# A change to a kernel

A Trainium2 kernel in raw Bass. Each change is traced through the code before it is run; then its result is given, and at the end why.

## The inputs

From the reference program:

~~~python
kernel_name = 'mk_decoder_preln_d2_seqx_r8_5ab0f9'
~~~

The reference program's inputs, by name, type and shape:

~~~text
x: float32 [2, 256, 512]
ctx_4096: float32 [2, 512, 512]
L0_attn_Wq: float32 [512, 512]
L0_attn_bq: float32 [512]
L0_attn_Wk: float32 [256, 512]
L0_attn_bk: float32 [256]
L0_attn_Wv: float32 [256, 512]
L0_attn_bv: float32 [256]
L0_xattn_x1_scale: float32 [1]
L0_xattn_x1_zp: float32 [1]
L0_xattn_x2_scale: float32 [1]
L0_xattn_x2_zp: float32 [1]
L0_ffn_W: float32 [512, 512]
L0_ffn_b: float32 [512]
L1_attn_w_qkv: float32 [1536, 512]
L1_attn_b_qkv: float32 [1536]
L1_attn_w_out: float32 [512, 512]
L1_attn_b_out: float32 [512]
L1_xattn_Wq: float32 [512, 4096]
L1_xattn_Wk: float32 [512, 1024]
L1_xattn_Wv: float32 [512, 1024]
L1_xattn_Wo: float32 [4096, 512]
L1_xattn_q_norm_w: float32 [128]
L1_xattn_k_norm_w: float32 [128]
L1_ffn_base_W: float32 [512, 512]
L1_ffn_base_b: float32 [512]
L1_ffn_router_W: float32 [15, 512]
L1_ffn_router_b: float32 [15]
L1_ffn_A: float32 [8, 16, 512]
L1_ffn_B: float32 [8, 512, 16]
L1_ffn_expert_map: int32 [15]
~~~

## The kernel

This version passes the check below. Parts that the changes do not touch are left out, as marked.

~~~python
from contextlib import ExitStack
import numpy as np
import concourse.bass as bass
from concourse import mybir
F32 = mybir.dt.float32
BF16 = mybir.dt.bfloat16
I32 = mybir.dt.int32
ALU = mybir.AluOpType
ACT = mybir.ActivationFunctionType
AX = mybir.AxisListType
P = 128
D = 512
NB = 2
SEQ = 256
T = NB * SEQ // P
C = D // P
CTX = 512
# ... lines 18 to 23 stand in the diff
XD = 128
KVH = 8
GQ = 4
KT_N = (CTX + SEQ) // P
# ... lines 28 to 35 left out
):
    ctx = ExitStack()
    def sb(name, shape, dt=F32):
        return ctx.enter_context(nc.sbuf_tensor(name, shape, dt))
    def sem(name):
        return ctx.enter_context(nc.semaphore(name))
    with ctx:
        X = sb("X", [P, T, D])
        XN = sb("XN", [P, T, D])
        XT = sb("XT", [P, C, T * P])
# ... lines 46 to 48 left out
        def shared_f32(at, n, **kw):
            return shared[:, at:at + n].rearrange("p (a b) -> p a b", **kw)
        def shared_bf16(at, n, **kw):
            return shared[:, at:at + n // 2].bitcast(BF16).rearrange("p (a b) -> p a b", **kw)
        TMP = shared_f32(0, T * D, a=T)
        G = shared_f32(2048, T * D, a=T)
# ... lines 55 to 64 left out
        XTH = XT[:, 0:2, :].bitcast(BF16).rearrange("p a (b t) -> p (a b) t", b=2)
        XTL = XT[:, 2:4, :].bitcast(BF16).rearrange("p a (b t) -> p (a b) t", b=2)
        CXTH = CXT[:, 0:2, :].bitcast(BF16).rearrange("p a (b t) -> p (a b) t", b=2)
        CXTL = CXT[:, 2:4, :].bitcast(BF16).rearrange("p a (b t) -> p (a b) t", b=2)
        ident = sb("ident", [P, P])
# ... lines 70 to 80 stand in the diff
        lnrs = sb("lnrs", [P, T])
        W0 = sb("W0", [P, 4, D])
# ... lines 83 to 110 stand in the diff
        colr = sb("colr", [1, NB, D])
# ... lines 112 to 162 left out
        pr = sb("pr", [P, T, 16])
# ... lines 164 to 169 left out
        pair = [ctx.enter_context(nc.psum_tensor(f"pair{i}", [P, 1024], F32)) for i in range(2)]
        S = [pair[0][:, 0:512], pair[0][:, 512:1024], pair[1][:, 0:512], pair[1][:, 512:1024]]
        TB = [ctx.enter_context(nc.psum_tensor(f"turn{i}", [P, 512], F32)) for i in range(2)]
        Sb, TBb = [s.bitcast(BF16) for s in S], [b[:].bitcast(BF16) for b in TB]
# ... lines 174 to 180 stand in the diff
        dve_step = sem("dve_step")
        ctx_turned, cxt_ready = sem("ctx_turned"), sem("cxt_ready")
        class Steps:
            def __init__(self, eng, s, base=0):
                self.eng, self.s, self.base, self.n = eng, s, base, 0
            def __call__(self, ins):
# ... lines 187 to 195 stand in the diff
                self.b_in = sem(f"{n}_b_in")
                self.w_turned = sem(f"{n}_w_turned")
# ... lines 198 to 302 stand in the diff
                if m >= 2:
                    pe.wait_ge(s.wt_act if m % 2 == 0 else s.wt_dve, i * (nw - nw // 2 if m % 2 == 0 else nw // 2) + m // 2)
                for c in range(C):
                    mm = nc.tensor.transpose(TB[m % 2][:, c * P:(c + 1) * P], W0[:, m, c * P:(c + 1) * P], ident[:])
                mm.then_inc(s.w_turned, 1)
# ... lines 308 to 335 stand in the diff
            sem(f"f0_{n}") for n in ("wabs", "wtotal", "wscale", "wquant", "wturned", "wqt"))
# ... lines 337 to 340 left out
            sem(f"x1_{n}") for n in ("proj", "natural", "meansq", "rms", "k_normed", "qk_turned", "qkt"))
        x_sc, x_nb, x_exp, x_p, x_pt, x_pta, x_ptv, x_pv, x_ot, x_y, x_ya, x_steps = (
            sem(f"x1_{n}") for n in ("scores", "neg_bias", "exps", "probs", "p_turned", "pt_act", "pt_dve",
                                     "pv", "ot", "y", "yadd", "steps"))
# ... lines 345 to 349 left out
        g_in, g_turned, g_wt, g_h, g_hT, g_lg, g_lgd, g_exp, g_sel, g_selturned, g_selT, g_w, g_wexp, g_y, g_oexp = (
# ... lines 351 to 358 stand in the diff
            for t in range(T):
                nc.vector.bn_stats(lnst[:, t, :], X[:, t, :]).then_inc(ln_stat, 1)
# ... lines 361 to 406 left out
        def _(sp):
            sp.dma_start(X[:], x.rearrange("b (t p) d -> p (b t) d", p=P)).then_inc(x_in, 16)
            with sp.Fori(0, 2) as i:
                sp.wait_ge(a0.w_turned, i * 4 + 1)
                wq = a0_wq.rearrange("(a i p) d -> a i p d", p=P, i=2)
                sp.dma_start(W0[:, 0, :], a0_wk.rearrange("(i p) d -> i p d", p=P)[i]).then_inc(a0.w_in, 16)
# ... lines 413 to 440 stand in the diff
            sp.wait_ge(ctx_turned, CT)
# ... lines 442 to 457 left out
            for t in range(T):
                sp.wait_ge(g_out, t + 1)
                sp.dma_start(out.rearrange("b (t p) d -> p (b t) d", p=P)[:, t], X[:, t, :]).then_inc(out_done, 16)
# ... lines 461 to 466 stand in the diff
            pool.dma_start(FW[:], f0_w.rearrange("(c p) d -> p c d", p=P)).then_inc(fw_in, 16)
            pool.dma_start(fb[:], f0_b.partition_broadcast(P)).then_inc(f0_bin, 16)
            pool.dma_start(boutb[:], a1_bout.partition_broadcast(P)).then_inc(a1_boutin, 16)
            pool.dma_start(wn[:, 0:1], x1_qn.rearrange("(p o) -> p o", o=1)).then_inc(x1_nin, 16)
# ... lines 471 to 492 stand in the diff
            pool.wait_ge(ctx_in, 16)
# ... lines 494 to 508 left out
            nc.gpsimd.tensor_scalar(WQN[:].rearrange("p c n -> p (c n)"), fwf, ROUND, None,
                                    ALU.subtract).then_inc(f0_wq, 1)
            ln_pool(pool, 2)
# ... lines 512 to 517 stand in the diff
            pool.sem_inc(x_so, 1)
            def split_weights(pair_of, src, done, i, n):
# ... lines 520 to 541 left out
        def _(pe):
# ... lines 543 to 556 stand in the diff
            pe.wait_ge(a0.o, 17)
            nc.tensor.matmul(OB[1][:, 0:1], ones[:], wab[:], start=True, stop=True).then_inc(f0_wtot, 1)
# ... lines 559 to 611 left out
            with pe.Fori(0, C) as i:
# ... lines 613 to 616 left out
                pe.wait_ge(a1.wt_dve, i + 1)
                for c in range(C):
# ... lines 619 to 625 stand in the diff
                for t in range(T):
                    mm = nc.tensor.transpose(TB[0][:, t * P:(t + 1) * P], AT[:, t, :], ident[:])
# ... lines 628 to 633 left out
            with pe.Fori(0, KVH) as i:
# ... lines 635 to 640 left out
                def turn(m, sources):
                    if m >= 2:
                        pe.wait_ge(x_trl, i * 7 + m - 1)
                    for k, src in enumerate(sources):
                        mm = nc.tensor.transpose(TB[m % 2][:, k * P:(k + 1) * P], src, ident[:])
                    mm.then_inc(x_turned, 1)
# ... lines 647 to 790 left out
        def _(act):
            def turned_weights(i, s, nw):
                k = nw - nw // 2
                for m in range(0, nw, 2):
                    act.wait_ge(s.w_turned, i * nw + m + 2)
                    nc.scalar.copy(WT[:, m].rearrange("p c f -> p (c f)"), TB[0][:]).then_inc(s.wt_act, 1)
            act.sem_inc(x_exp, 1)
# ... lines 798 to 804 stand in the diff
                nc.scalar.copy(CXTH[:, :, k * P:(k + 1) * P], TB[k % 2][:].rearrange("p (c n) -> p c n", c=C)
# ... lines 806 to 815 left out
            for c in range(C):
                act.wait_ge(f0_turned, c + 1)
                nc.scalar.copy(XQT[:, c, :], Sb[c][:, 0:512]).then_inc(f0_xqt, 1)
            for t in range(T):
# ... lines 820 to 828 stand in the diff
            with act.Fori(0, KVH) as i:
# ... lines 830 to 837 left out
                def turned_high(m):
                    act.wait_ge(x_turned, i * 7 + m + 1)
                    if m < 3:
                        nc.scalar.activation(KTH[:, m * 512:(m + 1) * 512], TB[m % 2][:], ACT.Copy,
                                             scale=wqk[:, 0:1]).then_inc(x_tr, 1)
                    else:
                        nc.scalar.copy(QTP[:, 0, m - 3, :], TB[m % 2][:]).then_inc(x_tr, 1)
                def exps(u):
# ... lines 846 to 848 left out
                    nc.scalar.activation(PX[:, u % 4, :], pair[u % 2][:, 0:KEYS], ACT.Exp, bias=xnb[:, u:u + 1],
                                         scale=cq[:, 0, u:u + 1], accum_out=xsum[:, u:u + 1]).then_inc(x_exp, 1)
# ... lines 851 to 896 left out
            for t in range(T):
                nc.scalar.activation(pr[:, t, 0:ROUTES], lg[:, t, :], ACT.Exp, bias=lmx[:, t:t + 1],
                                     accum_out=lsum[:, t:t + 1]).then_inc(g_exp, 1)
# ... lines 900 to 902 left out
# ... lines 903 to 915 stand in the diff
# ... lines 916 to 920 left out
            steps(nc.vector.tensor_scalar(qc[:, 1:2], qc[:, 0:1], qc[:, 3:4], float(D), ALU.mult, ALU.mult))
# ... lines 922 to 931 stand in the diff
                    nc.vector.tensor_copy(WT[:, m].rearrange("p c f -> p (c f)"), TB[1][:]).then_inc(s.wt_dve, 1)
            def into_x(i, a, t, done, steps, o, r):
                steps(nc.vector.tensor_tensor(osc[:].rearrange("p (h d) -> p h d", h=HG), o, r, ALU.mult))
                dve.wait_ge(a0.o, done + 1)
                dst = X[:, t, :].rearrange("p (a i f) -> p a i f", a=2, i=2)[:, a, i, :]
# ... lines 937 to 944 stand in the diff
            nc.vector.reciprocal(wsc[:, 1:2], wsc[:, 0:1]).then_inc(f0_wscale, 1)
# ... lines 946 to 951 left out
# ... lines 952 to 963 stand in the diff
            for b in range(NB):
# ... lines 965 to 988 left out
            steps(nc.vector.tensor_scalar(ascl[:], ascl[:], 127.0, None, ALU.mult))
# ... lines 990 to 1001 stand in the diff
# ... lines 1002 to 1019 left out
# ... lines 1020 to 1034 stand in the diff
                    nc.vector.tensor_tensor(X[:, t, :], X[:, t, :], S[t], ALU.add).then_inc(a1_yadd, 1)
# ... lines 1036 to 1195 left out
~~~

## The check

Each version is built for the chip and then run in the instruction-level simulator with its race detector on. The run must end, and the outputs must be finite and agree with the reference within bounds. A version can fail by a data race, a semaphore race, a deadlock, NaN or inf, wrong values, a read of memory that it has not written, or a refusal by the build. The simulator fills memory that was never written with NaN and refuses most reads of bytes that still belong to an earlier tile. The race detector takes semaphore waits and drains, with what follows from them, as order. Queue order serves between TensorE's matmuls and transposes, except in the row-tile case below; on another engine it does not order a compute instruction's write after an earlier compute instruction's read, whatever the distance. It also counts as data races, when nothing orders them, two engines on one PSUM bank and 32-partition quadrant, reads included; two matmuls from different row tiles of one tiling mode into one bank and quadrant; and two Pool instructions in which different Q7 cores both read or both write the same 16 partitions, the cores being counted from each operand's start partition. A wait on an engine's compute instruction covers its earlier compute instructions. Most reads of SBUF or PSUM bytes last written under another tensor's name are refused, padding included.

## Change 1, to the kernel above

~~~diff
--- before.py
+++ after.py
@@ -18,6 +18,8 @@
 CT = NB * CTX // P
 HD = 16
 HG = P // HD
+SCALE0 = float(1.0 / np.sqrt(np.float32(32)))
+SCALE1 = 0.25
 LN_EPS = 1e-5
 ROUND = 12582912.0
 NEG = -1.0e30
@@ -70,11 +72,9 @@
         identb = sb("identb", [P, P], BF16)
         ones = sb("ones", [P, P])
         onesb = sb("onesb", [P, 1], BF16)
-        causal = sb("causal", [P, 2 * P])
+        maskq = sb("maskq", [P, 2 * P], BF16)
+        maskk = sb("maskk", [P, 3 * P], BF16)
         neghalf = sb("neghalf", [P, 32])
-        pidx = sb("pidx", [P, 1], I32)
-        podd = sb("podd", [P, 1], I32)
-        evenodd = sb("evenodd", [P, 2])
         lnst = sb("lnst", [P, T, 6])
         lnmv = sb("lnmv", [P, T, 2])
         lnve = sb("lnve", [P, T])
@@ -83,28 +83,34 @@
         WT = sb("WT", [P, 4, C, P])
         WO = sb("WO", [P, C, P])
         WOT = sb("WOT", [P, D])
-        bqk = sb("bqk", [P, 3])
-        bvr = sb("bvr", [P, P])
+        brow = sb("brow", [P, 4 * P])
+        EXT = 64
+        KHI, KLO, QLO, ALI, MAX = 0, HD, 2 * HD, 3 * HD, 3 * HD + 3
+        ALB = sb("ALB", [P, HG, 2 * P])
+        QE = ALB[:].rearrange("p h k -> p (h k)").bitcast(BF16).rearrange("p (a t e) -> p a t e", a=2, t=T)
         KQ = sb("KQ", [P, 4 * T * P])
-        KM = KQ[:, 0:2 * T * P].rearrange("p (e t) -> p e t", e=2)
-        QT = KQ[:, 2 * T * P:].rearrange("p (a t) -> p a t", a=2)
-        VN = sb("VN", [P, T, P])
-        NS = 4
-        units = sb("units", [P, 3 * NS * 2 * P])
-        def units_at(n):
-            return units[:, n * NS * 2 * P:(n + 1) * NS * 2 * P].rearrange("p (n k) -> p n k", n=NS)
-        SS = units_at(0)
-        nmax = sb("nmax", [P, NS])
-        PR = units_at(1)
-        PRT = units_at(2)
-        rsum = sb("rsum", [P, 2, HG])
+        QR = KQ[:].bitcast(BF16).rearrange("p (g n) -> p g n", g=4)
+        KE = shared_bf16(0, T * HG * EXT, a=T)
+        KR = shared_bf16(1024, NB * 1024, a=NB)
+        NAT = shared_f32(2048, 4 * T * P, a=4)
+        VW = 2 * HD + 1
+        VX = shared_bf16(8192, T * HG * (VW + 1), a=T * HG)
+        RING = 4
+        WID = 3 * P
+        units = sb("units", [P, RING * 2 * WID])
+        PE32 = units[:].rearrange("p (r h k) -> p r h k", r=RING, h=2)
+        PEH = shared_bf16(9216, RING * 2 * WID, a=RING * 2).rearrange("p (r h) k -> p r h k", r=RING)
+        PEL = shared_bf16(9216 + RING * WID, RING * 2 * WID, a=RING * 2).rearrange("p (r h) k -> p r h k", r=RING)
+        nmax = sb("nmax", [P, 4, 2, HG])
         rinv = sb("rinv", [P, 2, HG])
         osc = sb("osc", [P, P])
+        olow = sb("olow", [P, 2, HG, HD])
         att = sb("att", [P, 2 * T * P])
         AT = att[:, 0:T * P].rearrange("p (t f) -> p t f", t=T)
         ATT = att[:, T * P:2 * T * P]
-        ALB = sb("ALB", [P, HG, 2 * P])
-        posr = sb("posr", [P, 2 * P])
+        posk = sb("posk", [P, T])
+        albf = sb("albf", [P, 1, T * HG])
+        albb = sb("albb", [P, 3, T * HG], BF16)
         qs = sb("qs", [P, 4])
         qsr = sb("qsr", [P, 2])
         qc = sb("qc", [P, 4])
@@ -174,7 +180,7 @@
         OB = [ctx.enter_context(nc.psum_tensor(f"acc{i}", [P, 512], F32)) for i in range(2)]
         x_in, ctx_in, fw_in, out_done = sem("x_in"), sem("ctx_in"), sem("fw_in"), sem("out_done")
         consts = sem("consts")
-        NCONST = 8
+        NCONST = 12
         zeroed, identb_done, qs_ready = sem("zeroed"), sem("identb_done"), sem("qscales_ready")
         ln_stat, ln_aggr, ln_var, ln_rstd, ln_norm = (sem(f"ln_{n}") for n in ("stat", "aggr", "var", "rstd", "norm"))
         ln_turned, xt_act, xt_dve = sem("ln_turned"), sem("xt_act"), sem("xt_dve")
@@ -187,9 +193,21 @@
                 self.n += 1
                 ins.then_inc(self.s, 1)
                 self.eng.wait_ge(self.s, self.base + self.n)
-        def self_units(na):
-            return [(a, b, qt, j) for a in range(na) for b in range(NB) for qt in range(2) for j in range(HG)]
-        LAG_T, LAG_V = 2, 3
+        LAG = 3
+        def self_order(na):
+            G, order, done = na * NB, [], 0
+            order += [("max", g, r) for g in range(2) for r in range(3)]
+            for g in range(G):
+                order.append(("turn", g, 0))
+                for j in range(HG // 2):
+                    order.append(("exp", g, j))
+                    if g + 2 < G and j < 3:
+                        order.append(("max", g + 2, j))
+                    if 4 * g + j >= LAG:
+                        order.append(("pv", (4 * g + j - LAG) // 4, (4 * g + j - LAG) % 4))
+            return order + [("pv", q // 4, q % 4) for q in range(4 * G - LAG, 4 * G)]
+        def fills(na):
+            return [o for o in self_order(na) if o[0] in ("max", "exp")]
         class SelfSems:
             def __init__(self, n):
                 self.w_in = sem(f"{n}_w_in")
@@ -198,105 +216,222 @@
                 self.wt_act = sem(f"{n}_wt_act")
                 self.wt_dve = sem(f"{n}_wt_dve")
                 self.proj = sem(f"{n}_proj")
-                self.qkv = sem(f"{n}_qkv")
+                self.nat = sem(f"{n}_nat")
+                self.high = sem(f"{n}_high")
+                self.low = sem(f"{n}_low")
+                self.turned = sem(f"{n}_turned")
+                self.out_act = sem(f"{n}_turned_act")
+                self.out_dve = sem(f"{n}_turned_dve")
                 self.scores = sem(f"{n}_scores")
-                self.masked = sem(f"{n}_masked")
+                self.max = sem(f"{n}_max")
+                self.msplit = sem(f"{n}_max_split")
                 self.exps = sem(f"{n}_exps")
-                self.p_turned = sem(f"{n}_p_turned")
-                self.pt = sem(f"{n}_pt")
+                self.phigh = sem(f"{n}_exp_high")
+                self.plow = sem(f"{n}_exp_low")
                 self.pv = sem(f"{n}_pv")
                 self.o = sem(f"{n}_o")
                 self.steps = sem(f"{n}_steps")
-                self.first = sem(f"{n}_first")
         a0 = SelfSems("a0")
         a1 = SelfSems("a1")
         a1_albi, a1_turned, a1_att, a1_y, a1_yadd = (sem(f"a1_{n}") for n in ("alibi", "att_turned", "att", "y", "yadd"))
+        a1_rows = sem("a1_rows")
         a1_wot_turned, a1_wot, a1_wo_in, a1_badd = (sem(f"a1_{n}") for n in ("wot_turned", "wot", "wo_in", "b_out"))
         def self_pe(pe, i, s, na):
-            U = self_units(na)
-            n, G = len(U), len(U) // HG
-            for st in range(n + LAG_V):
-                if st < n:
-                    a, b, qt, j = U[st]
-                    if st >= NS:
-                        pe.wait_ge(s.masked, i * n + st - NS + 1)
-                    r = 32 * (j // 2)
-                    q0 = b * SEQ + qt * P
-                    nc.tensor.matmul(S[st % NS][:, 0:P * (qt + 1)], QT[r:r + 32, a, q0:q0 + P],
-                                     KM[r:r + 32, j % 2, b * SEQ:b * SEQ + P * (qt + 1)],
-                                     start=True, stop=True).then_inc(s.scores, 1)
-                u = st - LAG_T
-                if 0 <= u < n:
-                    qt = U[u][2]
-                    pe.wait_ge(s.exps, i * n + u + 1)
-                    if u >= 2:
-                        pe.wait_ge(s.pt, i * n + u - 1)
-                    for k in range(qt + 1):
-                        mm = nc.tensor.transpose(TB[u % 2][:, k * P:(k + 1) * P], PR[:, u % NS, k * P:(k + 1) * P],
-                                                 ident[:])
-                    mm.then_inc(s.p_turned, 1)
-                u = st - LAG_V
-                if 0 <= u < n:
-                    a, b, qt, j = U[u]
-                    g = u // HG
-                    if j == 0 and g >= 2:
-                        pe.wait_ge(s.o, i * G + g)
-                    pe.wait_ge(s.pt, i * n + u + 1)
-                    for k in range(qt + 1):
-                        mm = nc.tensor.matmul(OB[g % 2][:, j * HD:(j + 1) * HD], PRT[:, u % NS, k * P:(k + 1) * P],
-                                              VN[:, 2 * b + k, j * HD:(j + 1) * HD], start=(k == 0), stop=(k == qt))
+            G, F = na * NB, fills(na)
+            NT, NMAX, NEXP = 2 + 2 * G, 3 * G, 4 * G
+            def turn(m):
+                if m < 2:
+                    pe.wait_ge(s.low, i * (na + 2) + 1)
+                elif m < 2 + G:
+                    pe.wait_ge(s.low, i * (na + 2) + 2 + (m - 2) // NB)
+                else:
+                    pe.wait_ge(s.msplit, i * G + m - 1 - G)
+                if m >= 2:
+                    pe.wait_ge(s.out_act if m % 2 == 0 else s.out_dve, i * (NT // 2) + m // 2)
+                for pr in range(HG // 2):
+                    for tt in range(2):
+                        b = m % 2 if m < 2 else (m - 2) % NB
+                        e = slice(pr * 2 * EXT, (pr + 1) * 2 * EXT)
+                        src = KE[:, 2 * b + tt, e] if m < 2 else QE[:, ((m - 2) % G) // NB, 2 * b + tt, e]
+                        o = (2 * pr + tt) * P
+                        mm = nc.tensor.transpose(TBb[m % 2][:, o:o + P], src, identb[:])
+                mm.then_inc(s.turned, 1)
+            def turned_ready(m):
+                pe.wait_ge(s.out_act if m % 2 == 0 else s.out_dve, i * (NT // 2) + m // 2 + 1)
+            def bank_free(f):
+                if f >= 2:
+                    kind, g, r = F[f - 2]
+                    if kind == "max":
+                        pe.wait_ge(s.max, i * NMAX + 3 * g + r + 1)
+                    else:
+                        pe.wait_ge(s.exps, i * NEXP + 4 * g + r + 1)
+            for m in range(2 + G):
+                turn(m)
+            f = 0
+            for kind, g, r in self_order(na):
+                b = g % NB
+                if kind == "turn":
+                    turn(2 + G + g)
+                elif kind == "max":
+                    if r == 0:
+                        turned_ready(b)
+                        turned_ready(2 + g)
+                    bank_free(f)
+                    qt, w = (0, P) if r == 0 else (1, 2 * P)
+                    for half in range(2):
+                        bank, n = pair[f % 2][:, half * 512:(half + 1) * 512], 512 // w
+                        nc.tensor.matmul(bank.rearrange("p (n k) -> p n k", n=n), identb[:],
+                                         maskq[:, 2 * P - w:].unsqueeze(1).to_broadcast([P, n, w]),
+                                         start=True, stop=False)
+                        for x in range(n):
+                            h = 2 * x + half + (0 if r == 0 else 4 * (r - 1))
+                            rows, o = slice((h % 2) * EXT, (h % 2 + 1) * EXT), (h // 2) * 2 * P
+                            mm = nc.tensor.matmul(bank[:, x * w:(x + 1) * w], QR[rows, g, o + qt * P:o + (qt + 1) * P],
+                                                  KR[rows, b, o:o + w], start=False, stop=(x == n - 1))
+                    mm.then_inc(s.scores, 1)
+                    f += 1
+                elif kind == "exp":
+                    if r == 0:
+                        turned_ready(2 + G + g)
+                    bank_free(f)
+                    for hh in range(2):
+                        bank, o, rows = pair[f % 2][:, hh * 512:hh * 512 + WID], r * 2 * P, slice(hh * EXT, (hh + 1) * EXT)
+                        nc.tensor.matmul(bank, identb[:], maskk[:], start=True, stop=False)
+                        nc.tensor.matmul(bank[:, 0:2 * P], KR[rows, b, o:o + P], QR[rows, g, o:o + 2 * P],
+                                         start=False, stop=False)
+                        mm = nc.tensor.matmul(bank[:, 2 * P:3 * P], KR[rows, b, o + P:o + 2 * P],
+                                              QR[rows, g, o + P:o + 2 * P], start=False, stop=True)
+                    mm.then_inc(s.scores, 1)
+                    f += 1
+                else:
+                    q = 4 * g + r
+                    if r == 0:
+                        pe.wait_ge(s.o, 2 * (i * G + g) + 1)
+                    pe.wait_ge(s.plow, i * NEXP + q + 1)
+                    for hh in range(2):
+                        h = 2 * r + hh
+                        for qt in range(2):
+                            out = OB[qt][:, h * VW:(h + 1) * VW]
+                            for kt in range(qt + 1):
+                                o = (qt + kt) * P
+                                v = VX[:, (2 * b + kt) * HG + h, 0:VW]
+                                nc.tensor.matmul(out, PEH[:, q % RING, hh, o:o + P], v, start=(kt == 0), stop=False)
+                                mm = nc.tensor.matmul(out, PEL[:, q % RING, hh, o:o + P], v, start=False,
+                                                      stop=(kt == qt))
                     mm.then_inc(s.pv, 1)
-        def self_act(act, i, s, na):
-            U = self_units(na)
-            n, G = len(U), len(U) // HG
-            for u, (a, b, qt, j) in enumerate(U):
-                w = P * (qt + 1)
-                act.wait_ge(s.masked, i * n + u + 1)
-                if u >= NS:
-                    act.wait_ge(s.p_turned, i * n + u - NS + 1)
-                if j == 0 and u // HG >= 2:
-                    act.wait_ge(s.o, i * G + u // HG)
-                nc.scalar.activation(PR[:, u % NS, 0:w], SS[:, u % NS, 0:w], ACT.Exp, bias=nmax[:, u % NS:u % NS + 1],
-                                     scale=-1.0, accum_out=rsum[:, (u // HG) % 2, j:j + 1]).then_inc(s.exps, 1)
-        def self_dve(dve, i, s, na, bias_of, finish):
-            U = self_units(na)
-            n, G = len(U), len(U) // HG
-            per = 2 if s is a0 else 1
-            steps = Steps(dve, s.steps, i * G * per)
-            dsteps = Steps(dve, s.first, i * LAG_T)
-            for st in range(n + LAG_V):
-                u = st - LAG_T
-                if st < n:
-                    dve.wait_ge(s.scores, i * n + st + 1)
-                    if st >= NS:
-                        dve.wait_ge(s.exps, i * n + st - NS + 1)
-                if 0 <= u < n:
-                    w = P * (U[u][2] + 1)
-                    dve.wait_ge(s.p_turned, i * n + u + 1)
-                    if u >= NS:
-                        dve.wait_ge(s.pv, i * n + u - NS + 1)
-                    nc.vector.tensor_copy(PRT[:, u % NS, 0:w], TB[u % 2][:, 0:w]).then_inc(s.pt, 1)
-                if st < n:
-                    a, b, qt, j = U[st]
-                    w = P * (qt + 1)
-                    bias, ns = bias_of(j)[:, 2 * P - w:2 * P], nmax[:, st % NS:st % NS + 1]
-                    if st < LAG_T:
-                        dsteps(nc.vector.scalar_tensor_tensor(out=SS[:, st % NS, 0:w], in0=S[st % NS][:, 0:w],
-                                                              scalar=-1.0, in1=bias, op0=ALU.mult, op1=ALU.subtract))
-                        nc.vector.tensor_reduce(ns, SS[:, st % NS, 0:w], AX.X, ALU.min).then_inc(s.masked, 1)
-                    else:
-                        nc.vector.tensor_tensor_reduce(
-                            out=SS[:, st % NS, 0:w], in0=S[st % NS][:, 0:w], in1=bias, scale=-1.0, scalar=3.0e38,
-                            op0=ALU.add, op1=ALU.min, accum_out=ns).then_inc(s.masked, 1)
-                u = st - LAG_V
-                if 0 <= u < n and U[u][3] == HG - 1:
-                    a, b, qt, j = U[u]
-                    g = u // HG
-                    dve.wait_ge(s.pv, i * n + u + 1)
-                    steps(nc.vector.reciprocal(rinv[:, g % 2, :], rsum[:, g % 2, :]))
-                    finish(i, a, 2 * b + qt, i * G + g, steps,
-                           OB[g % 2][:, 0:P].rearrange("p (h d) -> p h d", h=HG),
-                           rinv[:, g % 2, :].unsqueeze(2).to_broadcast([P, HG, HD])).then_inc(s.o, 1)
+        def heads(x):
+            return x.rearrange("p (n d) -> p n d", d=HD)
+        def rows_of(x, at, step=1):
+            return x.rearrange("p t (h e d) -> p (t h) e d", h=HG, d=HD)[:, :, at // HD:at // HD + step + 1:step, :]
+        def self_act(act, i, s, na, scale):
+            G = na * NB
+            NT, NEXP = 2 + 2 * G, 4 * G
+            def turned_out(m):
+                if m % 2 == 0:
+                    act.wait_ge(s.turned, i * NT + m + 1)
+                    dst = KR[:, m, :] if m < 2 else QR[:, (m - 2) % G, :]
+                    nc.scalar.copy(dst, TBb[m % 2]).then_inc(s.out_act, 1)
+            def high(q):
+                act.wait_ge(s.exps, i * NEXP + q + 1)
+                if q >= RING:
+                    act.wait_ge(s.pv, i * NEXP + q - RING + 1)
+                nc.scalar.copy(PEH[:, q % RING], PE32[:, q % RING]).then_inc(s.phigh, 1)
+            act.wait_ge(s.nat, 2 * i + 3)
+            nc.scalar.copy(rows_of(KE, 0, 2), heads(NAT[:, 0]).unsqueeze(2).to_broadcast([P, T * HG, 2, HD])
+                           ).then_inc(s.high, 1)
+            for a in range(na):
+                nc.scalar.activation(rows_of(QE[:, a], 0), heads(NAT[:, 2 + a]).unsqueeze(2).to_broadcast(
+                    [P, T * HG, 2, HD]), ACT.Copy, scale=scale).then_inc(s.high, 1)
+            nc.scalar.copy(VX[:, :, HD:2 * HD], heads(NAT[:, 1])).then_inc(s.high, 1)
+            for m in range(2 + G):
+                turned_out(m)
+            for kind, g, r in self_order(na):
+                q = 4 * g + r
+                if kind == "turn":
+                    turned_out(2 + G + g)
+                elif kind == "exp":
+                    f = fills(na).index((kind, g, r))
+                    act.wait_ge(s.scores, i * (3 * G + NEXP) + f + 1)
+                    if q >= RING:
+                        act.wait_ge(s.plow, i * NEXP + q - RING + 1)
+                    nc.scalar.activation(PE32[:, q % RING], pair[f % 2].rearrange("p (h k) -> p h k", h=2)[:, :, 0:WID],
+                                         ACT.Exp).then_inc(s.exps, 1)
+                    if q >= 1:
+                        high(q - 1)
+            high(4 * G - 1)
+        def self_dve(dve, i, s, na, scale, finish):
+            G, nw = na * NB, na + 2
+            NT, NMAX, NEXP = 2 + 2 * G, 3 * G, 4 * G
+            per = 4 if s is a0 else 3
+            steps = Steps(dve, s.steps, i * (1 + G + 2 * G * per))
+            def turned_out(m):
+                if m % 2 == 1:
+                    dve.wait_ge(s.turned, i * NT + m + 1)
+                    dst = KR[:, m, :] if m < 2 else QR[:, (m - 2) % G, :]
+                    nc.vector.tensor_copy(dst.bitcast(F32), TB[m % 2][:]).then_inc(s.out_dve, 1)
+            def low(q):
+                dve.wait_ge(s.phigh, i * NEXP + q + 1)
+                nc.vector.tensor_tensor(PEL[:, q % RING], PE32[:, q % RING], PEH[:, q % RING],
+                                        ALU.subtract).then_inc(s.plow, 1)
+            dve.wait_ge(s.b_in, i * 16 * nw + 16 * nw)
+            for pr in range(2):
+                dve.wait_ge(s.proj, 2 * i + pr + 1)
+                nc.vector.tensor_tensor(
+                    NAT[:, 0:nw, 2 * pr * P:2 * (pr + 1) * P].rearrange("p m (t f) -> p t m f", t=2),
+                    pair[pr].rearrange("p (t m f) -> p t m f", t=2, m=4)[:, :, 0:nw, :],
+                    brow[:, 0:nw * P].rearrange("p (m f) -> p m f", m=nw).unsqueeze(1).to_broadcast([P, 2, nw, P]),
+                    ALU.add).then_inc(s.nat, 1)
+            steps(nc.vector.memset(QE[:, 0:na].rearrange("p a t (h e) -> p (a t h) e", h=HG)[:, :, MAX:MAX + 2], 0.0))
+            dve.wait_ge(s.high, i * nw + 1)
+            nc.vector.tensor_tensor(rows_of(KE, KLO)[:, :, 0], heads(NAT[:, 0]), rows_of(KE, KHI)[:, :, 0],
+                                    ALU.subtract).then_inc(s.low, 1)
+            for a in range(na):
+                dve.wait_ge(s.high, i * nw + 2 + a)
+                nc.vector.scalar_tensor_tensor(out=rows_of(QE[:, a], QLO)[:, :, 0], in0=heads(NAT[:, 2 + a]),
+                                               scalar=scale, in1=rows_of(QE[:, a], 0)[:, :, 0], op0=ALU.mult,
+                                               op1=ALU.subtract).then_inc(s.low, 1)
+            dve.wait_ge(s.high, i * nw + nw)
+            nc.vector.tensor_tensor(VX[:, :, 0:HD], heads(NAT[:, 1]), VX[:, :, HD:2 * HD],
+                                    ALU.subtract).then_inc(s.low, 1)
+            for m in range(2 + G):
+                turned_out(m)
+            for kind, g, r in self_order(na):
+                a, b, q = g // NB, g % NB, 4 * g + r
+                if kind == "turn":
+                    turned_out(2 + G + g)
+                elif kind == "max":
+                    f = fills(na).index((kind, g, r))
+                    n, w = (HG, P) if r == 0 else (HG // 2, 2 * P)
+                    dst = nmax[:, g, 0, :] if r == 0 else nmax[:, g, 1, (r - 1) * n:r * n]
+                    dst = dst.rearrange("p (x e) -> p e x", e=2)
+                    dve.wait_ge(s.scores, i * (NMAX + NEXP) + f + 1)
+                    nc.vector.tensor_reduce(dst, pair[f % 2].rearrange("p (e x k) -> p e x k", e=2, k=w), AX.X, ALU.max,
+                                            negate=True).then_inc(s.max, 1)
+                    if r == 2:
+                        rows = QE[:, a, 2 * b:2 * b + 2].rearrange("p t (h e) -> p t h e", h=HG)
+                        dve.wait_ge(s.max, i * NMAX + 3 * g + 3)
+                        steps(nc.vector.tensor_copy(rows[:, :, :, MAX], nmax[:, g]))
+                        nc.vector.tensor_tensor(rows[:, :, :, MAX + 1], nmax[:, g], rows[:, :, :, MAX],
+                                                ALU.subtract).then_inc(s.msplit, 1)
+                elif kind == "exp":
+                    if q >= 2:
+                        if q - 2 >= RING:
+                            dve.wait_ge(s.pv, i * NEXP + q - 2 - RING + 1)
+                        low(q - 2)
+                elif kind == "pv":
+                    if q + LAG == 4 * G:
+                        for x in (4 * G - 2, 4 * G - 1):
+                            dve.wait_ge(s.pv, i * NEXP + x - RING + 1)
+                            low(x)
+                    if r == 3:
+                        dve.wait_ge(s.pv, i * NEXP + q + 1)
+                        for qt in range(2):
+                            o = OB[qt][:, 0:HG * VW].rearrange("p (h e) -> p h e", h=HG)
+                            steps(nc.vector.reciprocal(rinv[:, qt, :], o[:, :, 2 * HD]))
+                            steps(nc.vector.tensor_copy(olow[:, qt], o[:, :, 0:HD]))
+                            steps(nc.vector.tensor_tensor(olow[:, qt], o[:, :, HD:2 * HD], olow[:, qt], ALU.add))
+                            finish(i, a, 2 * b + qt, 2 * (i * G + g) + qt, steps, olow[:, qt],
+                                   rinv[:, qt, :].unsqueeze(2).to_broadcast([P, HG, HD])).then_inc(s.o, 1)
         def turn_weights(pe, i, s, nw):
             pe.wait_ge(s.w_in, i * 16 * nw + 16 * nw)
             for m in range(nw):
@@ -308,28 +443,13 @@
         def project_qkv(pe, i, s, nw):
             pe.wait_ge(s.wt_act, i * (nw - nw // 2) + (nw - nw // 2))
             pe.wait_ge(s.wt_dve, i * (nw // 2) + nw // 2)
-            for n, m in enumerate([0] + list(range(2, nw))):
+            for t in range(T):
                 for c in range(C):
-                    mm = nc.tensor.matmul(S[n], WT[:, m, c, :], XT[:, c, :], start=(c == 0), stop=(c == C - 1))
-                mm.then_inc(s.proj, 1)
-            for t in range(T):
-                for c in range(C):
-                    mm = nc.tensor.matmul(S[3][:, t * P:(t + 1) * P], XT[:, c, t * P:(t + 1) * P], WT[:, 1, c, :],
-                                          start=(c == 0), stop=(c == C - 1))
-            mm.then_inc(s.proj, 1)
-        def qkv_dve(dve, i, s, nw, scale):
-            dve.wait_ge(s.b_in, i * 16 * nw + 16 * nw)
-            dve.wait_ge(s.proj, i * nw + 1)
-            for e in range(2):
-                nc.vector.tensor_scalar(KM[:, e, :], S[0], bqk[:, 0:1], evenodd[:, e:e + 1], ALU.add,
-                                        ALU.mult).then_inc(s.qkv, 1)
-            for m in range(nw - 2):
-                dve.wait_ge(s.proj, i * nw + 2 + m)
-                nc.vector.tensor_scalar(QT[:, m, :], S[1 + m], bqk[:, 1 + m:2 + m], scale, ALU.add,
-                                        ALU.mult).then_inc(s.qkv, 1)
-            dve.wait_ge(s.proj, i * nw + nw)
-            nc.vector.tensor_tensor(VN[:], S[3].rearrange("p (t f) -> p t f", t=T),
-                                    bvr[:].unsqueeze(1).to_broadcast([P, T, P]), ALU.add).then_inc(s.qkv, 1)
+                    mm = nc.tensor.matmul(S[t][:, 0:nw * P].rearrange("p (m f) -> p m f", m=nw),
+                                          XT[:, c, t * P:(t + 1) * P], WT[:, 0:nw, c, :], start=(c == 0),
+                                          stop=(c == C - 1))
+                if t % 2 == 1:
+                    mm.then_inc(s.proj, 1)
         m0_norm, m0_turned, m0_xqt = sem("m0_quantised"), sem("m0_turned"), sem("m0_xqt")
         m0_col, m0_colr, m0_prod = sem("m0_colsum"), sem("m0_colrow"), sem("m0_product")
         f0_wabs, f0_wtot, f0_wscale, f0_wq, f0_wturned, f0_wqt = (
@@ -351,8 +471,7 @@
             sem(f"f1_{n}") for n in ("in", "turned", "wt", "h", "hT", "logits", "logits_max", "exps", "sel",
                                      "sel_turned", "selT", "w", "wexp", "y", "oexp"))
         ctx_q = sem("ctx_quantised")
-        m0_q1, m0_q2, m0_y, f0_q1, f0_q2, f0_mab, f0_x1 = (
-            sem(n) for n in ("m0_scaled", "m0_clipped", "m0_added", "f0_scaled", "f0_clipped", "f0_maxabs", "f0_added"))
+        quant, m0_y, f0_mab, f0_x1 = (sem(n) for n in ("quantiser_step", "m0_added", "f0_maxabs", "f0_added"))
         x_sq, x_ri, f1_bdone, g_out = sem("x1_squares"), sem("x1_rsum_inv"), sem("f1_bias_added"), sem("f1_out")
         block = ctx.enter_context(nc.Block())
         def ln_dve(dve, n):
@@ -413,28 +532,28 @@
                 sp.dma_start(W0[:, 1, :], a0_wv.rearrange("(i p) d -> i p d", p=P)[i]).then_inc(a0.w_in, 16)
                 for a in range(2):
                     sp.dma_start(W0[:, 2 + a, :], wq[a][i]).then_inc(a0.w_in, 16)
-                sp.wait_ge(a0.qkv, i * 5 + 1)
-                bq = a0_bq.rearrange("(a i p o) -> a i p o", p=P, i=2, o=1)
-                sp.dma_start(bqk[:, 0:1], a0_bk.rearrange("(i p o) -> i p o", p=P, o=1)[i]).then_inc(a0.b_in, 16)
+                sp.wait_ge(a0.nat, 2 * i + 1)
+                bq = a0_bq.rearrange("(a i p) -> a i p", p=P, i=2)
+                sp.dma_start(brow[:, 0:P], a0_bk.rearrange("(i p) -> i p", p=P)[i].partition_broadcast(P)
+                             ).then_inc(a0.b_in, 16)
+                sp.dma_start(brow[:, P:2 * P], a0_bv.rearrange("(i p) -> i p", p=P)[i].partition_broadcast(P)
+                             ).then_inc(a0.b_in, 16)
                 for a in range(2):
-                    sp.dma_start(bqk[:, 1 + a:2 + a], bq[a][i]).then_inc(a0.b_in, 16)
-                sp.dma_start(bvr[:], a0_bv.rearrange("(i p) -> i p", p=P)[i].partition_broadcast(P)
-                             ).then_inc(a0.b_in, 16)
+                    sp.dma_start(brow[:, (2 + a) * P:(3 + a) * P], bq[a][i].partition_broadcast(P)
+                                 ).then_inc(a0.b_in, 16)
             with sp.Fori(0, C) as i:
                 sp.wait_ge(a0.w_turned, 9)
                 sp.wait_ge(a1.w_turned, i * 3 + 1)
                 w = a1_wqkv.rearrange("(m i p) d -> m i p d", m=3, p=P)
-                bb = a1_bqkv.rearrange("(m i p o) -> m i p o", m=3, p=P, o=1)
+                bb = a1_bqkv.rearrange("(m i p) -> m i p", m=3, p=P)
                 for m, src in enumerate((1, 2, 0)):
                     sp.dma_start(W0[:, m, :], w[src][i]).then_inc(a1.w_in, 16)
                 sp.wait_ge(a1_wot_turned, i + 1)
                 sp.dma_start(WO[:], a1_wout.rearrange("(c p) (i f) -> i p c f", p=P, f=P)[i]).then_inc(a1_wo_in, 16)
-                sp.wait_ge(a0.qkv, 11)
-                sp.wait_ge(a1.qkv, i * 4 + 1)
-                sp.dma_start(bqk[:, 0:1], bb[1][i]).then_inc(a1.b_in, 16)
-                sp.dma_start(bqk[:, 1:2], bb[0][i]).then_inc(a1.b_in, 16)
-                sp.dma_start(bvr[:], a1_bqkv.rearrange("(m i p) -> m i p", m=3, p=P)[2][i].partition_broadcast(P)
-                             ).then_inc(a1.b_in, 16)
+                sp.wait_ge(a0.nat, 5)
+                sp.wait_ge(a1.nat, 2 * i + 1)
+                for m, src in enumerate((1, 2, 0)):
+                    sp.dma_start(brow[:, m * P:(m + 1) * P], bb[src][i].partition_broadcast(P)).then_inc(a1.b_in, 16)
             sp.wait_ge(a1_badd, T)
             sp.dma_start(f1b[:], f1_b.partition_broadcast(P)).then_inc(f1_base_in, 16)
             sp.wait_ge(a1_wot_turned, C + 1)
@@ -461,6 +580,8 @@
             sp.wait_ge(out_done, 16 * T)
         @block.gpsimd
         def _(pool):
+            def ones_of_rows(x, at, n):
+                return nc.gpsimd.memset(x.rearrange("p t (h e) -> p (t h) e", h=HG)[:, :, at:at + n], 1.0)
             pool.dma_start(CX[:], ctx_4096.rearrange("b (k p) d -> p (b k) d", p=P)).then_inc(ctx_in, 16)
             for n, a in enumerate((m0_s1, m0_z1, m0_s2, m0_z2)):
                 pool.dma_start(qs[:, n:n + 1], a.partition_broadcast(P)).then_inc(m0_in, 16)
@@ -471,22 +592,33 @@
             pool.dma_start(wn[:, 1:2], x1_kn.rearrange("(p o) -> p o", o=1)).then_inc(x1_nin, 16)
             pool.dma_start(rbb[:], f1_rb.partition_broadcast(P)).then_inc(f1_bin, 16)
             pool.dma_start(mapi[:], f1_map.rearrange("(p o) -> p o", o=1)).then_inc(f1_bin, 16)
+            masks = G[:, 0:2, :].rearrange("p t d -> p (t d)")[:, 0:5 * P]
             nc.gpsimd.memset(ident[:], 0.0).then_inc(zeroed, 1)
-            nc.gpsimd.memset(causal[:], 0.0).then_inc(zeroed, 1)
+            nc.gpsimd.memset(masks, 0.0).then_inc(zeroed, 1)
+            nc.gpsimd.memset(QE.rearrange("p a t e -> p (a t e)"), 0.0).then_inc(zeroed, 1)
+            nc.gpsimd.memset(KE.rearrange("p t e -> p (t e)"), 0.0).then_inc(zeroed, 1)
+            nc.gpsimd.memset(VX[:], 1.0).then_inc(consts, 1)
             nc.gpsimd.memset(neghalf[:], -0.5).then_inc(consts, 1)
             nc.gpsimd.memset(ones[:], 1.0).then_inc(consts, 1)
             nc.gpsimd.memset(onesb[:], 1.0).then_inc(consts, 1)
-            nc.gpsimd.iota(pidx[:], [[0, 1]], base=0, channel_multiplier=1).then_inc(consts, 1)
-            nc.gpsimd.iota(posr[:], [[1, 2 * P]], base=1 - SEQ, channel_multiplier=0,
+            nc.gpsimd.iota(posk[:], [[0, NB], [P, 2]], base=1 - SEQ, channel_multiplier=1,
                            allow_small_or_imprecise_dtypes=True).then_inc(consts, 1)
             nc.gpsimd.iota(expi[:], [[1, NE], [0, RANK]], base=0, channel_multiplier=0,
                            allow_small_or_imprecise_dtypes=True).then_inc(consts, 1)
-            pool.wait_ge(zeroed, 2)
+            pool.wait_ge(zeroed, 4)
+            ones_of_rows(QE.rearrange("p a t e -> p (a t) e"), ALI, 3).then_inc(consts, 1)
+            ones_of_rows(KE, MAX, 2).then_inc(consts, 1)
             nc.gpsimd.affine_select(out=ident[:], in_=ident[:], compare_op=ALU.not_equal, fill=1.0, base=0,
                                     pattern=[[-1, P]], channel_multiplier=1).then_inc(consts, 1)
-            nc.gpsimd.affine_select(out=causal[:, P:2 * P], in_=causal[:, P:2 * P], compare_op=ALU.is_ge, fill=NEG,
+            nc.gpsimd.affine_select(out=masks[:, P:2 * P], in_=masks[:, P:2 * P], compare_op=ALU.is_ge, fill=NEG,
                                     base=0, pattern=[[-1, P]], channel_multiplier=1).then_inc(consts, 1)
+            for k in (2, 4):
+                nc.gpsimd.affine_select(out=masks[:, k * P:(k + 1) * P], in_=masks[:, k * P:(k + 1) * P],
+                                        compare_op=ALU.is_ge, fill=NEG, base=0, pattern=[[1, P]],
+                                        channel_multiplier=-1).then_inc(consts, 1)
             pool.wait_ge(consts, NCONST)
+            nc.gpsimd.tensor_copy(maskq[:], masks[:, 0:2 * P]).then_inc(identb_done, 1)
+            nc.gpsimd.tensor_copy(maskk[:], masks[:, 2 * P:5 * P]).then_inc(identb_done, 1)
             nc.gpsimd.tensor_copy(identb[:], ident[:]).then_inc(identb_done, 1)
             ln_pool(pool, 0)
             tmp = CXT[:].rearrange("p c n -> p (c n)")
@@ -512,6 +644,11 @@
             pool.wait_ge(f0_ms, 1)
             nc.gpsimd.tensor_tensor(rrs[:], msq[:], neghalf[:, 0:T], ALU.pow).then_inc(f0_rms, 1)
             ln_pool(pool, 3)
+            pool.wait_ge(f0_x1, 2 * T)
+            nc.gpsimd.memset(KE.rearrange("p t e -> p (t e)"), 0.0).then_inc(zeroed, 1)
+            nc.gpsimd.memset(VX[:], 1.0).then_inc(a1_rows, 1)
+            pool.wait_ge(zeroed, 5)
+            ones_of_rows(KE, MAX, 2).then_inc(a1_rows, 1)
             ln_pool(pool, 4)
             pool.sem_inc(x_skv, 1)
             pool.sem_inc(x_sq_w, 1)
@@ -543,14 +680,13 @@
             for s in (a0.w_turned, a1.w_turned, a1_wot_turned, x_proj, x_y):
                 pe.sem_inc(s, 1)
             pe.wait_ge(consts, NCONST)
-            pe.wait_ge(identb_done, 1)
+            pe.wait_ge(identb_done, 3)
             ln_pe(pe, 0, 0)
             xt_ready(pe, 0)
             with pe.Fori(0, 2) as i:
                 pe.wait_ge(a0.o, i * 8 + 1)
                 turn_weights(pe, i, a0, 4)
                 project_qkv(pe, i, a0, 4)
-                pe.wait_ge(a0.qkv, i * 5 + 5 + 1)
                 self_pe(pe, i, a0, 2)
             pe.wait_ge(fw_in, 16)
             pe.wait_ge(f0_wabs, 1)
@@ -619,7 +755,6 @@
                     mm = nc.tensor.transpose(TB[1][:, c * P:(c + 1) * P], WO[:, c, :], ident[:])
                 mm.then_inc(a1_wot_turned, 1)
                 project_qkv(pe, i, a1, 3)
-                pe.wait_ge(a1.qkv, i * 4 + 4 + 1)
                 pe.wait_ge(a1_wot, i + 1)
                 self_pe(pe, i, a1, 1)
                 pe.wait_ge(a1.o, i * 4 + 4 + 1)
@@ -798,7 +933,7 @@
             ln_act(act, 0)
             with act.Fori(0, 2) as i:
                 turned_weights(i, a0, 4)
-                self_act(act, i, a0, 2)
+                self_act(act, i, a0, 2, SCALE0)
             act.wait_ge(ctx_q, 3)
             for k in range(CT):
                 act.wait_ge(ctx_turned, k + 1)
@@ -820,9 +955,10 @@
                 act.wait_ge(f0_y, t + 1)
                 nc.scalar.activation(G[:, t, :], TMP[:, t, :], ACT.Gelu).then_inc(f0_gelu, 1)
             ln_act(act, 1)
+            act.wait_ge(a1_rows, 2)
             with act.Fori(0, C) as i:
                 turned_weights(i, a1, 3)
-                self_act(act, i, a1, 1)
+                self_act(act, i, a1, 1, SCALE1)
                 act.wait_ge(a1_turned, i + 1)
                 nc.scalar.copy(ATT[:], TB[0][:]).then_inc(a1_att, 1)
             ln_split_act(act, 2)
@@ -903,13 +1039,10 @@
             nc.scalar.mul(wexp[:], TB[1][:], 2.0).then_inc(g_wexp, 1)
         @block.vector
         def _(dve):
-            for s in (a0.qkv, a0.o, a1.qkv, a1.o, a1_yadd, x_ya, x_sq, x_ot):
+            for s in (a0.nat, a0.o, a1.nat, a1.o, a1_yadd, x_ya, x_sq, x_ot):
                 dve.sem_inc(s, 1)
             steps = Steps(dve, dve_step)
             dve.wait_ge(consts, NCONST)
-            steps(nc.vector.tensor_scalar(podd[:], pidx[:], 4, 1, ALU.logical_shift_right, ALU.bitwise_and))
-            steps(nc.vector.tensor_copy(evenodd[:, 1:2], podd[:]))
-            steps(nc.vector.tensor_scalar(evenodd[:, 0:1], evenodd[:, 1:2], -1.0, 1.0, ALU.mult, ALU.add))
             dve.wait_ge(x_in, 16)
             ln_dve(dve, 0)
             ln_copy_dve(dve, 0)
@@ -922,10 +1055,14 @@
             steps(nc.vector.tensor_tensor(qc[:, 2:3], qs[:, 0:1], qs[:, 2:3], ALU.mult))
             dve.wait_ge(fw_in, 16)
             nc.vector.tensor_reduce(wab[:], FW[:], AX.XY, ALU.add, apply_absolute_value=True).then_inc(f0_wabs, 1)
+            alb = albf[:, 0, :].rearrange("p (t h) -> p t h", h=HG)
             for j in range(HG):
                 slope = float(np.float32(1.0) / np.power(np.float32(2.0), np.float32((j + 1) * 8.0 / 32)))
-                nc.vector.scalar_tensor_tensor(out=ALB[:, j, :], in0=posr[:], scalar=slope, in1=causal[:],
-                                               op0=ALU.mult, op1=ALU.add).then_inc(a1_albi, 1)
+                nc.vector.tensor_scalar(alb[:, :, j], posk[:], slope, None, ALU.mult).then_inc(a1_albi, 1)
+            dve.wait_ge(a1_albi, HG)
+            for part in range(3):
+                steps(nc.vector.tensor_copy(albb[:, part, :], albf[:, 0, :]))
+                steps(nc.vector.tensor_tensor(albf[:, 0, :], albf[:, 0, :], albb[:, part, :], ALU.subtract))
             def turned_weights(i, s, nw):
                 for m in range(1, nw, 2):
                     dve.wait_ge(s.w_turned, i * nw + m + 2)
@@ -937,8 +1074,7 @@
                 return nc.vector.tensor_tensor(dst, dst, osc[:], ALU.add)
             with dve.Fori(0, 2) as i:
                 turned_weights(i, a0, 4)
-                qkv_dve(dve, i, a0, 4, float(1.0 / np.sqrt(np.float32(32))))
-                self_dve(dve, i, a0, 2, lambda j: causal, into_x)
+                self_dve(dve, i, a0, 2, SCALE0, into_x)
             dve.wait_ge(a0.o, 17)
             dve.wait_ge(f0_wtot, 1)
             steps(nc.vector.tensor_scalar(wsc[:, 0:1], OB[1][:, 0:1], 1.0 / (D * D), 1e-5, ALU.mult, ALU.max))
@@ -952,12 +1088,12 @@
             dve.wait_ge(ln_norm, 2 * T)
             for t in range(T):
                 nc.vector.tensor_scalar(TMP[:, t, :], XN[:, t, :], qsr[:, 0:1], qs[:, 1:2], ALU.mult,
-                                        ALU.add).then_inc(m0_q1, 1)
-            for t in range(T):
-                dve.wait_ge(m0_q1, t + 1)
-                nc.vector.tensor_scalar(TMP[:, t, :], TMP[:, t, :], 0.0, 255.0, ALU.max, ALU.min).then_inc(m0_q2, 1)
-            for t in range(T):
-                dve.wait_ge(m0_q2, t + 1)
+                                        ALU.add).then_inc(quant, 1)
+            for t in range(T):
+                dve.wait_ge(quant, t + 1)
+                nc.vector.tensor_scalar(TMP[:, t, :], TMP[:, t, :], 0.0, 255.0, ALU.max, ALU.min).then_inc(quant, 1)
+            for t in range(T):
+                dve.wait_ge(quant, T + t + 1)
                 nc.vector.tensor_scalar(XQ[:, t, :], TMP[:, t, :], ROUND, ROUND + 128.0, ALU.add,
                                         ALU.subtract).then_inc(m0_norm, 1)
             context_low(range(CT))
@@ -990,12 +1126,12 @@
             steps(nc.vector.tensor_scalar(adq[:], amx[:], 1.0 / 127.0, wsc[:, 0:1], ALU.mult, ALU.mult))
             for t in range(T):
                 nc.vector.tensor_scalar(TMP[:, t, :], XN[:, t, :], rrs[:, t:t + 1], ascl[:, t:t + 1], ALU.mult,
-                                        ALU.mult).then_inc(f0_q1, 1)
-            for t in range(T):
-                dve.wait_ge(f0_q1, t + 1)
-                nc.vector.tensor_scalar(TMP[:, t, :], TMP[:, t, :], -128.0, 127.0, ALU.max, ALU.min).then_inc(f0_q2, 1)
-            for t in range(T):
-                dve.wait_ge(f0_q2, t + 1)
+                                        ALU.mult).then_inc(quant, 1)
+            for t in range(T):
+                dve.wait_ge(quant, 2 * T + t + 1)
+                nc.vector.tensor_scalar(TMP[:, t, :], TMP[:, t, :], -128.0, 127.0, ALU.max, ALU.min).then_inc(quant, 1)
+            for t in range(T):
+                dve.wait_ge(quant, 3 * T + t + 1)
                 nc.vector.tensor_scalar(XQ[:, t, :], TMP[:, t, :], ROUND, ROUND, ALU.add,
                                         ALU.subtract).then_inc(f0_q, 1)
             dve.wait_ge(f0_bin, 16)
@@ -1020,15 +1156,17 @@
             add_bias(boutb, a1_badd, 3)
             def into_at(i, a, t, done, steps, o, r):
                 return nc.vector.tensor_tensor(AT[:, t, :].rearrange("p (h d) -> p h d", h=HG), o, r, ALU.mult)
+            ke_rows = KE.rearrange("p t (h e) -> p (t h) e", h=HG)[:, :, ALI:ALI + 3]
+            dve.wait_ge(a1_rows, 2)
+            for part in range(3):
+                nc.vector.tensor_copy(ke_rows[:, :, part], albb[:, part, :]).then_inc(a1_albi, 1)
+            dve.wait_ge(a1_albi, HG + 3)
             with dve.Fori(0, C) as i:
                 turned_weights(i, a1, 3)
                 dve.wait_ge(a1_wot_turned, i + 2)
                 nc.vector.tensor_copy(WOT[:], TB[1][:]).then_inc(a1_wot, 1)
-                qkv_dve(dve, i, a1, 3, 0.25)
-                dve.wait_ge(a1_albi, i + HG)
-                self_dve(dve, i, a1, 1, lambda j: ALB[:, j, :], into_at)
-                dve.wait_ge(a1.masked, i * 32 + 32)
-                nc.vector.tensor_scalar(ALB[:], ALB[:], 0.25, None, ALU.mult).then_inc(a1_albi, 1)
+                self_dve(dve, i, a1, 1, SCALE1, into_at)
+                nc.vector.tensor_scalar(ke_rows, ke_rows, 0.25, None, ALU.mult).then_inc(a1_albi, 1)
                 for t in range(T):
                     dve.wait_ge(a1_y, i * T + t + 1)
                     dve.wait_ge(a1_yadd, i * T + t + 1)
~~~

### Trace

1. Hunks in order.
 - Scale constants; masks become `maskq`/`maskk` in bf16; `pidx`, `podd`, `evenodd` go.
 - `bqk`/`bvr` become `brow`. `KE`, `KR`, `NAT`, `VX`, `PEH`, `PEL` are views of `shared`; `QE` is a view of `ALB`, `QR` of `KQ`, `PE32` of `units`.
 - NCONST goes from 8 to 12. There is a new `self_order`, new semaphores, and new `self_pe`, `self_act`, `self_dve`.
 - `project_qkv` is token-major into S[0..3]. `qkv_dve` is removed.
 - The quantiser semaphores merge into `quant`. SP bias loads change, and Pool gets new constants plus a re-initialisation before a1.
 - ALiBi is now three bf16 parts inside `KE`.

2. View sizes in words. `KE` is 2048 bf16, 0..1024. `KR` is 1024..2048. `NAT` is 2048..4096. `VX` is 32*34/2=544, at 8192..8736. `PEH` is 9216..10752 and `PEL` 10752..12288. They do not overlap. The size of `shared` and most of its other tenants are left out. `QE` is 2*4*512=4096 bf16, exactly ALB's 2048 words. `QR` fills KQ, and `units` stays 3072 words. Net own-tensor growth is a few hundred bytes.

3. Is NCONST right? VX, neghalf, ones, onesb, posk and expi give 6; two `ones_of_rows` give 8; ident and the masks' P:2P give 10; k in (2,4) gives 12. `zeroed` gets 4 increments before the wait for 4. The masks live in G, which NAT overwrites; NAT needs `s.proj`, and PE first waited `identb_done` 3, after both mask copies.

4. Extended layout. KE groups 0 and 2 hold K high, group 1 K low. QE groups 0 and 1 hold Q high, group 2 Q low. The product is hi*hi + lo*hi + hi*lo. Columns 48..50 are ones in QE and ALiBi in KE (zero for a0); 51 and 52 are ones in KE and split -max in QE. `rows_of(KE, 0, 2)` slices 0:3:2, as needed.

5. Projection. For each t, N is nw*128 ≤ 512, one bank, with groups one after another. `proj` rises twice per trip, and DVE waits 2*i+pr+1. `nat` starts at 1 and gains 2 per trip: ACT waits 2i+3 and SP waits 2i+1, so `brow` is overwritten only after both previous adds. a0 ends at 5, which SP awaits. Bias DMAs number 4 and 3, matching `16 * nw`.

6. What stood behind the removed `a0.qkv` wait in PE? The first fill writes pair[0] with no `bank_free`. `turn(0)` waits `s.low` at i*(na+2)+1, incremented after both NAT adds, so DVE's reads are finished. In a1, WOT's read of TB[1] also precedes `low` on DVE, and `turn(1)` follows that wait. The a1 residual reads of S end before the next trip's `wt_dve`, awaited by `project_qkv`.

7. Turns. NT is 10 for a0 and 6 for a1, half per parity. m=2 waits out_act 5i+1; m=9 waits out_dve 5i+4. Each bf16 bank holds 8*128=1024 elements. ACT copies bf16 and DVE copies the same bytes as 512 fp32 words, with finite exponents. The second turn of g waits msplit i*G+g+1. QR's rewrite follows it, hence the max matmuls.

8. Maxima. For r=0 each half holds heads 2x+half with w=128. For r=1,2 w=256 and heads are 2x+half+4(r-1). DVE's `(x e)` destination matches. `maskq` keeps q-k ≥ 0. The mask matmul sets bits across the bank, and later ones accumulate with start=False.

9. Could row tiles collide? In max fills h%2 equals half, so a bank sees only rows 0:64 or only 64:128. Exp fills use `hh` for both bank and rows, in the same pairing. The full-height mask matmul belongs to a different tiling mode, so the named same-mode collision does not arise.

10. Exponentials. Columns 0:128 are (kt0,qt0), 128:256 (kt0,qt1), 256:384 (kt1,qt1). `maskk` is diagonal, zero, diagonal. PV reads o=(qt+kt)*P: 0, 128, 256. VW=33 gives 264 columns of OB; column 32 is the row sum. Groups in each OB bank close before the next opens, so clearing bits there, as the Trainium skill's PSUM page describes, harms none.

11. Does the order deadlock?
 - a0: exp 0 waits on turn 0, whose maxima came first. ACT issues high(q-1) at exp(q), and DVE issues low(q-2) there.
 - PE's pv(q-3) follows exp(q); low(q-3) was issued at exp(q-1).
 - At the middle q=6, ACT waits plow(2), issued at exp(4).
 - Group g ends at pv(4g+3), after exp(4g+6). PE then waits `s.o` only for the next group, starting with 1 and gaining 2 per group.
 - Tail, 4G=16: DVE does low(14) and low(15) at pv(13). high(15) waits pv(11), already issued. The cycle closes nowhere.

12. Ring reuse. PE32 slot q%4 waits plow(q-4), itself after phigh(q-4), covering both readers. PEH and PEL wait pv(q-4). At the next trip the slots are free because `nat` follows `proj`, and PE projects after all PV.

13. DVE's own hazards. The `steps` base is 1+G+2G*per, with per 4 (osc included) or 3, matching the emitted count. `rinv` and `olow` are rewritten after a `pv` wait, which PE gave only after `s.o`. `osc` is rewritten after later `steps` waits. The QE MAX memset follows DVE's wait on the last odd turn, m=9 or 5.

14. a1 initialisation. TMP and f0 data overwrite KE, so Pool waits `f0_x1` 2*T, clears KE and sets VX and MAX. ACT and DVE wait `a1_rows` 2; `zeroed` reaches 5. The increments of `f0_x1` are left out, so 2*T cannot be confirmed. DVE writes ALiBi and waits HG+3. Scaling by 0.25 per trip is exact and matches eight heads of slope step; PE's next KE read waits `low`, later on the same engine.

15. Quantiser: m0 uses t+1 and T+t+1, f0 uses 2T+t+1 and 3T+t+1, all from DVE. Semaphores grow by 10 in the two classes plus `a1_rows`, less a net 3: +8. The total against the limit cannot be formed.

16. Weighing: no printed line shows a fault. The riskiest new access is the first fill into pair[0] without a bank wait, closed by `pe.wait_ge(s.low, i * (na + 2) + 1)`. What remains is unprinted: tenants of `shared` beside concurrent context work, the `f0_x1` count and the semaphore total. The forecast is that the version passes.

Verdict before the run: it passes the check (chance of passing: 72 in 100).

### Result

The version passed the check.

## Why change 1 passed

A near version failed with a data race:

~~~text
PsumBankConflict: PSUM bank conflict (core 0): PE WRITE(pair0) and the earlier PE WRITE(pair0) both use PSUM bank 0, partitions 0-31, and nothing orders them: the earlier instruction is PE instruction #98 and engine PE is only synchronized with PE instructions through #80. PSUM collision: two Tensor Engine matmuls from different row tiles (stationary operands at SBUF partitions 0 and 64, tiling mode 64x128) write the same PSUM bank quadrant (partitions 0-127 and 0-127) without ordering. The PE array runs different row tiles of one tiling mode concurrently; on trn2 this is NRT error 1004 (PSUM_COLLISION) at 4 or more fp32 columns per matmul and silently wrong sums at 1-2 columns.
[cut]
~~~

From that version to this one (the hunks that bear on the fault; 2 others are left out):

~~~diff
--- before.py
+++ after.py
@@ -285,8 +285,8 @@
                                          start=True, stop=False)
                         for x in range(n):
-                            h = x + n * half + (0 if r == 0 else 4 * (r - 1))
+                            h = 2 * x + half + (0 if r == 0 else 4 * (r - 1))
                             rows, o = slice((h % 2) * EXT, (h % 2 + 1) * EXT), (h // 2) * 2 * P
                             mm = nc.tensor.matmul(bank[:, x * w:(x + 1) * w], QR[rows, g, o + qt * P:o + (qt + 1) * P],
-                                                  KR[rows, b, o:o + w], start=False, stop=True)
+                                                  KR[rows, b, o:o + w], start=False, stop=(x == n - 1))
                     mm.then_inc(s.scores, 1)
                     f += 1
@@ -404,6 +404,7 @@
                     n, w = (HG, P) if r == 0 else (HG // 2, 2 * P)
                     dst = nmax[:, g, 0, :] if r == 0 else nmax[:, g, 1, (r - 1) * n:r * n]
+                    dst = dst.rearrange("p (x e) -> p e x", e=2)
                     dve.wait_ge(s.scores, i * (NMAX + NEXP) + f + 1)
-                    nc.vector.tensor_reduce(dst, pair[f % 2].rearrange("p (n k) -> p n k", n=n), AX.X, ALU.max,
+                    nc.vector.tensor_reduce(dst, pair[f % 2].rearrange("p (e x k) -> p e x k", e=2, k=w), AX.X, ALU.max,
                                             negate=True).then_inc(s.max, 1)
                     if r == 2:
~~~

The easiest place to break is a "max" fill. It writes several heads into one PSUM bank, and each head's operands lie at partitions 0 or 64 by `(h % 2) * EXT`. `h = 2 * x + half + (0 if r == 0 else 4 * (r - 1))` keeps this right: both other terms are even, so `h % 2 == half`. Every 64-row matmul in one bank then uses one row tile. Exp fills pair `hh` with bank and rows the same way.

The near version had `h = x + n * half`, with n 4 or 2. Heads 0 and 1 (x = 0, 1) of the first fill thus went from partitions 0 and 64 into bank 0. This is what the message reports: `pair0`, "stationary operands at SBUF partitions 0 and 64, tiling mode 64x128". It names instruction #98; that these two heads are the pair is likely. The rule is in the message and the skill's PSUM page, which agree: different row tiles of one mode may not write one bank and quadrant unordered, since queue order does not separate them.

The new head order also needs `dst.rearrange("p (x e) -> p e x", e=2)` in the reduce, or maxima would go to the wrong heads (not run).

On a chip. No chip run of this version is shown, and a pass in the simulator leaves that open.

The trace in hindsight. The forecast was right. Step 9 decided it: "in max fills h%2 equals half", true for r = 0, 1 and 2. Step 8 rightly matched the reduce's destination to it. Step 16 ranked the first fill of `pair[0]` as riskiest; that is sound too, but the near run broke at step 9's place.

Step 13's base recounts to 1+4+8*4 = 37 for a0 and 1+2+4*3 = 15 for a1. Both match the `steps` calls that one trip makes.

Steps 2, 14 and 15 left open the tenants of `shared`, the `f0_x1` count and the semaphore total; the pass settles these for the checker.

To carry over. When matmuls with 64-row operands share a PSUM bank, list the start partition of each matmul per bank for every loop index, and check that one bank sees one row tile. If the head order changes for this, check that the reader's access pattern changes with it.
